# A change to a kernel

A Trainium2 kernel in raw Bass. Each change is traced through the code before it is run; then its result is given, and at the end why.

## The inputs

From the reference program:

~~~python
kernel_name = 'mk_gnn_preln_d1_gnn_r8_5e6148'
~~~

The reference program's inputs, by name, type and shape:

~~~text
x: float32 [12500, 32]
src: int32 [400000]
dst: int32 [400000]
edge_attr_16: float32 [400000, 16]
edge_type_8: int32 [400000]
node_type_4: int32 [12500]
L0_gnn_hetero_w: float32 [4, 32, 32]
L0_gnn_hetero_b: float32 [4, 32]
L0_gnn_edge_type_emb: float32 [8, 16]
L0_gnn_edge_attr_w: float32 [16, 16]
L0_gnn_att_w: float32 [96, 1]
L0_gnn_lin_w: float32 [48, 32]
~~~

## The kernel

This version passes the check below. Parts that the changes do not touch are left out, as marked.

~~~python
import concourse.bass as bass
from concourse import mybir
from contextlib import ExitStack
N_NODES = 12500
N_EDGES = 400000
F_IN = 32
F_EDGE = 16
N_NODE_TYPES = 4
N_EDGE_TYPES = 8
SLOPE = 0.2
P = 128
EPP = N_EDGES // P
NPP = -(-N_NODES // P)
N_PAD = P * NPP
T = 25
CHUNKS = EPP // T
U = 5
ITERS = CHUNKS // U
TURN = T // 5
AHEAD = 2
BLOCK = 5
BPC = T // BLOCK
N_BLOCKS = N_EDGES // BLOCK
NO_ROWS = 10
DIGITS = (98, 4, 4, 8, 8)
DIGIT_AT = (0, 98, 102, 106, 114)
KD = sum(DIGITS)
LO = 128
PICK_T = 4
PICKS = -(-T // PICK_T)
PART_AT = (0, 12, 24, T)
TS = (2, 2, 2, 2, 2)
TS_BEFORE = (0, 2, 4, 6, 8)
TS_ITER = sum(TS)
TSM = max(TS)
SEL = CHUNKS * TSM
G = 5
TG = T // G
YW = F_IN + 2
NG = 7
GN = NPP // NG
VW = F_IN + 1
RW = F_IN + 3
META = 2 * T + 1
BIG = 3.0e38
OUT_OF = -float(2 ** 126)
ROUND = 12582912.0
N7 = 7
NODE_ITERS = NPP // N7
WARM_UP = 14
MB = N7 * N_NODE_TYPES
def gnn_kernel(nc, x, meta, dst_rows, dst_tmajor, type_tmajor, sel_src, row_edges, row_last, edge_attr_t, node_type,
               hetero_wT, hetero_bT, edge_type_emb, edge_attr_w, att_w, lin_w, out):
    fp32, bf16, i32 = mybir.dt.float32, mybir.dt.bfloat16, mybir.dt.int32
    ALU, ACT, AX = mybir.AluOpType, mybir.ActivationFunctionType, mybir.AxisListType
    ds = bass.ds
    table_dram = nc.dram_tensor("table_dram", (N_PAD, YW), fp32, kind="Internal").ap()
    digit_dram = nc.dram_tensor("digit_dram", (len(DIGITS), CHUNKS, T * P), bf16, kind="Internal").ap()
    score_dram = nc.dram_tensor("score_dram", (N_PAD,), fp32, kind="Internal").ap()
    sel_code_dram = nc.dram_tensor("sel_code_dram", (CHUNKS, TSM * P), mybir.dt.float16, kind="Internal").ap()
    rows_dram = nc.dram_tensor("rows_dram", (N_EDGES + N_PAD * BLOCK, RW), fp32, kind="Internal").ap()
# ... lines 62 to 66 left out
    with ctx:
        def sb(name, shape, dt=fp32):
            return ctx.enter_context(nc.sbuf_tensor(name, shape, dt))
        def sem(name):
            return ctx.enter_context(nc.semaphore(name))
# ... lines 72 to 99 left out
        table = node_buf[:, 0:NPP * YW].rearrange("p (n f) -> p n f", f=YW)
        def in_node_buf(at, shape, parts=P):
            size = shape[0] * shape[1]
            return node_buf[0:parts, at:at + size].rearrange("p (a b) -> p a b", b=shape[1])
# ... lines 104 to 124 left out
        meta_sb = [sb(f"meta{u}", [P, META], i32) for u in range(U)]
        attr_sb = [sb(f"attr{u}", [G * F_EDGE, TG * P]) for u in range(U)]
        hib_sb = [sb(f"hib{u}", [P, T * P], bf16) for u in range(U)]
        gath = [sb(f"gath{u}", [P, T, YW]) for u in range(U)]
        rows = [sb(f"rows{u}", [P, T, RW]) for u in range(U)]
        onehot = sb("onehot", [P, -(-EPP // 2)])
        onehot_last = sb("onehot_last", [P, (T - PART_AT[2]) * P])
        digit_i = node_buf[:, 0:EPP].bitcast(i32)
        digit_b = [onehot[:].bitcast(bf16)[:, 0:EPP], *(b[:, 0:EPP] for b in hib_sb[1:])]
        type_i = h[:].rearrange("p n f -> p (n f)")[:, 0:EPP].bitcast(i32)
        eae_s = in_node_buf(0, [2, TG * P // 2], G * F_EDGE)
        eae = in_node_buf(TG * P, [2, TG * P // 2], G * F_EDGE)
        dstc = [sb(f"dstc{u}", [P, T + 1]) for u in range(U)]
        hic = [sb(f"hic{u}", [P, BPC]) for u in range(U)]
        loc = [sb(f"loc{u}", [P, BPC]) for u in range(U)]
        sign_hi = hi_f[:, 0:BPC * P // 2].bitcast(bf16).rearrange("p (t m) -> p t m", m=P)
        sign_lo = hi_f[:, BPC * P // 2:BPC * (P + NPP) // 2].bitcast(bf16).rearrange("p (t m) -> p t m", m=NPP)
        pen = sb("pen", [P, T])
        dscore = sb("dscore", [P, T])
        msg = in_node_buf(2 * TG * P, [T, VW])
        alpha = sb("alpha", [P, T])
        mrun = sb("mrun", [P, T + 1])
        args = sb("args", [P, 2, T])
        wts = sb("wts", [P, 2, T])
        terms = in_node_buf(2 * TG * P + T * VW, [VW, T + 1])
        keep = sb("keep", [P, VW, T + 1])
        sums = sb("sums", [P, VW, T + 1])
        sel_code = sb("sel_code", [P, SEL], mybir.dt.float16)
        sel_node = sb("sel_node", [P, SEL])
        code_sb = [dst_f[:, (NG + u) * (TSM * P // 2):(NG + u + 1) * (TSM * P // 2)].bitcast(mybir.dt.float16)
                   for u in range(U)]
        sel_onehot = dst_f[:, 0:NG * TSM * P // 2].bitcast(bf16).rearrange("p (g e) -> p g e", g=NG)
        onehot_parts = [onehot[:, 0:PART_AT[1] * P], dst_f[:, NG * TSM * P // 2 + U * TSM * P // 2:][:, 0:PART_AT[1] * P], onehot_last[:]]
        sel_mask = sb("sel_mask", [P, TSM, GN])
        sel_prod = h[:].rearrange("p n f -> p (n f)")[:, T * NPP:T * NPP + VW * GN].rearrange("p (f n) -> p f n", n=GN)
        table_group = [table[:, g * GN:(g + 1) * GN, 0:VW].rearrange("p n f -> p f n") for g in range(NG)]
        part_rest = [b[:].rearrange("p a b -> p (a b)")[:, 0:VW * GN].rearrange("p (f n) -> p f n", n=GN)
                     for b in (*rows, *hm)]
        def part_of(k, g):
            return parts[:, k, g, :].rearrange("p (f n) -> p f n", n=GN)
# ... lines 165 to 170 left out
        is_last = hm[1][:].rearrange("p a b -> p (a b)")[:, 0:NPP * BLOCK].rearrange("p (n j) -> p n j", j=BLOCK)
        no_rows = gath[0][:].rearrange("p a b -> p (a b)")[:, 0:NO_ROWS * RW].rearrange("p (n f) -> p n f", f=RW)
        sel_tmp = [h[:].rearrange("p n f -> p (n f)")[:, k * 2 * SEL:(k + 1) * 2 * SEL] for k in range(3)]
        differ = sb("differ", [P, P], bf16)
# ... lines 175 to 196 left out
        before_me = sb("before_me", [P, P])
        tile_rows = sb("tile_rows", [P, RW])
        next_row = sb("next_row", [P, 2])
        mg = sb("mg", [P, 8])
        merge_idx = sb("merge_idx", [P, 2], i32)
        def bank(name, n=1):
            return ctx.enter_context(nc.psum_tensor(name, [P, n, 512], fp32))
        ps_attr = bank("ps_attr", 2)
        ps_msg = bank("ps_msg", 2)
        ps_pick = bank("ps_pick", 2)
        ps_misc = bank("ps_misc", 2)
        ps_sel = ps_misc
        ps_signs = ps_msg[:, 1, 2 * G * VW:2 * G * VW + NPP]
        ps_hmT = [ps_attr, ps_pick]
        weights_in = sem("weights_in")
        zeroed = sem("zeroed")
        diag_in = sem("diag_in")
        x_in = sem("x_in")
        dst_in = sem("dst_in")
        consts = sem("consts")
        dve_step = sem("dve_step")
        signs_ready = sem("signs_ready")
        signs_mm = sem("signs_mm")
        signs_summed = sem("signs_summed")
        places_ready = sem("places_ready")
        sign_parts_ready = sem("sign_parts_ready")
# ... lines 223 to 225 left out
        node_b7_ready = sem("node_b7_ready")
        maskT_sb = sem("maskT_sb")
        head_counted = sem("head_counted")
        var_ready = sem("var_ready")
# ... lines 230 to 236 left out
        table_out = sem("table_out")
# ... lines 238 to 253 left out
        sel_mm = sem("sel_mm")
        sel_read = sem("sel_read")
        gather_turns = sem("gather_turns")
        meta_in = [sem(f"meta_in{u}") for u in range(U)]
        attr_in = [sem(f"attr_in{u}") for u in range(U)]
        hib_in = [sem(f"hib_in{u}") for u in range(U)]
        gathered = [sem(f"gathered{u}") for u in range(U)]
        stored = [sem(f"stored{u}") for u in range(U)]
        attr_mm = sem("attr_mm")
        eae_scaled = sem("eae_scaled")
        eae_ready = sem("eae_ready")
        msg_mm = sem("msg_mm")
        msg_added = sem("msg_added")
        onehot_ready = sem("onehot_ready")
        pick_mm = sem("pick_mm")
        picked = sem("picked")
        args_ready = sem("args_ready")
        exp_done = sem("exp_done")
        keep_ready = sem("keep_ready")
        sums_ready = sem("sums_ready")
        rows_sums = sem("rows_sums")
        head_idx_ready = sem("head_idx_ready")
        own_in = sem("own_in")
        tails_in = sem("tails_in")
        mtail_mm = sem("mtail_mm")
        targs_ready = sem("targs_ready")
# ... lines 280 to 310 left out
        def count(n):
            return n + 1
        def selected(i, u):
            return i * TS_ITER + TS_BEFORE[u]
        def start_at_one(eng, *sems):
            for s in sems:
                eng.sem_inc(s, 1)
        def is_unsorted(eng):
            eng.wait_ge(unsorted_ready, 1)
            return eng.value_load(unsorted_i[0:1, 0:1], min_val=0, max_val=1)
        block = ctx.enter_context(nc.Block())
        @block.sync
        def _(sp):
            def load_hib(c, u):
                for k, (n, at) in enumerate(zip(DIGITS, DIGIT_AT)):
                    sp.dma_start(hib_sb[u][at:at + n, :], digit_dram[k, ds(c, 1), :].rearrange("a e -> (a e)")
                                 .partition_broadcast(n)).then_inc(hib_in[u], 16)
            def load_code(c, u):
                sp.dma_start(code_sb[u], sel_code_dram[ds(c, 1), :].rearrange("a e -> (a e)")
                             .partition_broadcast(P)).then_inc(code_in[u], 16)
            def load_attr(c, u):
                sp.dma_start(attr_sb[u][:], edge_attr_t[:, ds(c, 1), :].rearrange("k a m -> k (a m)")).then_inc(
                    attr_in[u], 16)
# ... lines 334 to 378 left out
            with sp.Fori(1, ITERS) as i:
                for u in range(U):
                    sp.wait_ge(sums_ready, count(i * U + u + 1 - U))
                    sp.dma_start(meta_sb[u][:], meta[:, ds(i * U + u, 1), :].rearrange("p a m -> p (a m)")).then_inc(
                        meta_in[u], 16)
# ... lines 384 to 388 left out
            flag = is_unsorted(sp)
            sp.wait_ge(sel_mm, count(ITERS * TS_ITER))
            sp.dma_start(x_sb, x).then_inc(x_in, 16)
            with sp.If(flag < 1):
# ... lines 393 to 481 left out
        def _(act):
# ... lines 483 to 492 left out
            with act.Fori(0, NODE_ITERS // 2) as i:
                for k in range(2):
# ... lines 495 to 497 left out
                    for b, w in enumerate((4 * P, 3 * P)):
                        last = nc.scalar.copy(hmT[k][:, b * 4 * P:b * 4 * P + w], ps_hmT[k][:, b, 0:w])
                    last.then_inc(hmT_sb, 1)
            act.wait_ge(tab_sb, NODE_ITERS + 2)
            for g in range(NG):
# ... lines 503 to 506 left out
            for g in range(NG):
                act.wait_ge(rest_ready, NG + g + 1)
                last = nc.scalar.copy(part_of(2, g), part_rest[g])
            last.then_inc(parts_ready, 1)
            act.wait_ge(parts_ready, 1)
            act.wait_ge(head_counted, 1)
            act.wait_ge(table_out, 16)
            def scale_attr(c):
                act.wait_ge(attr_mm, c + 1)
                act.wait_ge(eae_ready, count(c))
                nc.scalar.mul(eae_s, ps_attr[0:G * F_EDGE, :, 0:TG * P // 2], SLOPE).then_inc(eae_scaled, 1)
            def chunk(i, u, final):
                c = i * U + u
                act.wait_ge(places_ready, c + 1)
                act.wait_ge(signs_mm, count(c))
                for t in range(BPC):
                    nc.scalar.activation(sign_hi[:, t, :], half128[:], ACT.Sign, bias=hic[u][:, t:t + 1],
                                         scale=-1.0)
                    last = nc.scalar.activation(sign_lo[:, t, :], half128[:, 0:NPP], ACT.Sign,
                                                bias=loc[u][:, t:t + 1], scale=-1.0)
                last.then_inc(signs_ready, 1)
                act.wait_ge(args_ready, c + 1)
                nc.scalar.activation(wts[:], args[:], ACT.Exp).then_inc(exp_done, 1)
                act.wait_ge(stored[u], i * 16 + 1)
                nc.scalar.copy(rows[u][:, :, VW], mrun[:, 1:T + 1])
                nc.scalar.copy(rows[u][:, :, VW + 1], dstc[u][:, 1:T + 1])
                act.wait_ge(exp_done, c + 1)
                act.wait_ge(sums_ready, count(c))
                nc.scalar.copy(keep[:, :, 1:T + 1], wts[:, 1:2, :].broadcast_to([P, VW, T])).then_inc(
                    keep_ready, 1)
                if not final:
                    scale_attr(c + 1)
                act.wait_ge(sums_ready, count(c + 1))
                nc.scalar.copy(rows[u][:, :, 0:VW], sums[:, :, 1:T + 1].rearrange("p f t -> p t f")).then_inc(
                    rows_sums, 1)
                act.wait_ge(rows_sums, count(c + 1))
                act.dma_start(rows_pm[:, ds(c * T, T), :], rows[u][:]).then_inc(stored[u], 16)
# ... lines 544 to 560 left out
        def _(pe):
            pe.sem_inc(tab_mm, 2)
            start_at_one(pe, pick_mm, msg_mm, sel_mm, signs_mm)
            pe.wait_ge(weights_in, 9 * 16)
            nc.tensor.matmul(ps_misc[:, 0, 0:YW], het_wT[:], scores_w[:], start=True, stop=True)
# ... lines 566 to 571 left out
            def transposes(n, k):
                pe.wait_ge(hm_ready, n + 1)
                if not isinstance(n, int) or n:
                    pe.wait_ge(hmT_sb, n)
                    pe.wait_ge(maskT_sb, n)
                nc.tensor.transpose(ps_msg[0:MB, k, 0:P], hmask[k][:], ident[:])
                for j in range(N7):
                    last = nc.tensor.transpose(ps_hmT[k][:, j // 4, j % 4 * P:(j % 4 + 1) * P], hm[k][:, j, :],
                                               ident[:])
                last.then_inc(hmT_mm, 1)
            def products(n, k):
                pe.wait_ge(hmT_sb, count(n + 1))
                pe.wait_ge(maskT_sb, count(n + 1))
                pe.wait_ge(tab_sb, n + 1)
                nc.tensor.matmul(ps_misc[:, k, 0:N7 * YW], maskT[k][:], node_b7[:].rearrange("p a b -> p (a b)"),
                                 start=True, stop=False)
                for j in range(N7):
                    last = nc.tensor.matmul(ps_misc[:, k, j * YW:(j + 1) * YW], hmT[k][:, j * P:(j + 1) * P],
                                            node_w[:], start=False, stop=(j == N7 - 1))
                last.then_inc(tab_mm, 1)
            pe.wait_ge(zeros_ready, 1)
            pe.wait_ge(dev_ready, 1)
            zeros = sums[:].rearrange("p f t -> p (f t)").bitcast(bf16)
            for _ in range(WARM_UP):
                nc.tensor.matmul(ps_pick[:, 0, 0:512], zeros[:, 0:P], zeros[:, 0:512], start=True, stop=True)
            transposes(0, 0)
            with pe.Fori(0, NODE_ITERS // 2 - 1) as i:
# ... lines 599 to 609 left out
            pe.wait_ge(diag_in, 3 * G * 16)
            def select(i, u, j):
                pe.wait_ge(sel_onehot_ready if j else sel_first_ready, i * U + u + 1)
                pe.wait_ge(sel_read, count(selected(i, u) + (j - 1 if j > 1 else 0)))
                for g in range(NG):
                    for k in range(3):
                        last = nc.tensor.matmul(ps_sel[:, j % 2, 0:VW * GN], sel_onehot[:, g, j * P:(j + 1) * P],
                                                parts[:, k, g, :], start=(g == 0 and k == 0),
                                                stop=(g == NG - 1 and k == 2))
                last.then_inc(sel_mm, 1)
            def dst_scores(c, g):
                pe.wait_ge(onehot_ready, c + 1)
                pe.wait_ge(picked, count(c * PICKS + (g - 1 if g else 0)))
                for t in range(g * PICK_T, min(T, (g + 1) * PICK_T)):
                    j = t - g * PICK_T
                    k = t // PART_AT[1]
                    at = (t - PART_AT[k]) * P
                    last = nc.tensor.matmul(ps_pick[:, g % 2, j * LO:(j + 1) * LO],
                                            onehot_parts[k][0:KD, at:at + P], s_dst[0:KD, :],
                                            start=True, stop=True)
                last.then_inc(pick_mm, 1)
            def attr_product(i, u):
                pe.wait_ge(attr_in[u], (i + 1) * 16)
                for b in range(2):
                    last = nc.tensor.matmul(ps_attr[0:G * F_EDGE, b, 0:TG * P // 2], attr_w[:],
                                            attr_sb[u][:, b * (TG * P // 2):(b + 1) * (TG * P // 2)],
                                            start=True, stop=True)
                last.then_inc(attr_mm, 1)
            def chunk(i, u, final):
                c = i * U + u
                after = (i if u < U - 1 else i + 1, (u + 1) % U)
                dst_scores(c, 0)
                dst_scores(c, 1)
                if not final:
                    select(*after, 0)
                dst_scores(c, 2)
                dst_scores(c, 3)
                pe.wait_ge(eae_ready, count(c + 1))
                if not final:
                    attr_product(*after)
                pe.wait_ge(msg_added, count(c))
                pe.wait_ge(signs_summed, count(c + 1))
                eae_flat = eae.rearrange("k a b -> k (a b)")
                for g in range(TG):
                    last = nc.tensor.matmul(ps_msg[:, g // 3, g % 3 * G * VW:(g % 3 + 1) * G * VW],
                                            eae_flat[:, g * P:(g + 1) * P], msg_w[:], start=True, stop=True)
                last.then_inc(msg_mm, 1)
                for g in range(4, PICKS):
                    dst_scores(c, g)
                if not final:
                    select(*after, 1)
                pe.wait_ge(signs_ready, c + 1)
                pe.wait_ge(msg_added, count(c + 1))
                for t in range(BPC):
                    last = nc.tensor.matmul(ps_signs, sign_hi[:, t, :], sign_lo[:, t, :], start=(t == 0),
                                            stop=(t == BPC - 1))
                last.then_inc(signs_mm, 1)
            attr_product(0, 0)
            pe.wait_ge(parts_ready, 1)
            for j in range(TS[0]):
                select(0, 0, j)
            with pe.Fori(0, ITERS - 1) as i:
                for u in range(U):
                    chunk(i, u, False)
            for u in range(U):
                chunk(ITERS - 1, u, u == U - 1)
            pe.wait_ge(sign_parts_ready, 1)
            for k in range(3):
                last = nc.tensor.matmul(ps_misc[:, 1, 0:NPP], differ[:], sign_parts[:, k, :], start=(k == 0),
                                        stop=(k == 2))
            last.then_inc(differ_mm, 1)
            flag = is_unsorted(pe)
            with pe.If(flag < 1):
# ... lines 683 to 692 left out
                    pe.wait_ge(merge_keys, t + 1)
                    nc.tensor.transpose(ps_misc[:, 0, 0:P], mtail[:], ident[:])
                    nc.tensor.transpose(ps_misc[:, 0, P:2 * P], contrib[:], ident[:]).then_inc(merge_keys_mm, 1)
                    pe.wait_ge(merge_exp, t + 1)
                    nc.tensor.transpose(ps_misc[:, 1, 0:P], wtail[:], ident[:]).then_inc(merge_wT_mm, 1)
                    pe.wait_ge(merge_wT_sb, t + 1)
                    nc.tensor.matmul(ps_misc[:, 1, 2 * P:2 * P + VW], wtailT[:], tile_rows[:, 0:VW], start=True,
                                     stop=True).then_inc(merge_sum_mm, 1)
        @block.vector
        def _(dve):
            v = nc.vector
            dve.sem_inc(tab_sb, 2)
            start_at_one(dve, maskT_sb, eae_ready, signs_summed, picked, msg_added, sums_ready, sel_read)
            steps = [0]
            def done(ins, at=0):
                steps[0] += 1
                ins.then_inc(dve_step, 1)
                dve.wait_ge(dve_step, at + steps[0])
            def step(ins):
                steps[0] += 1
                ins.then_inc(dve_step, 1)
                return steps[0]
            def need(k, at):
                dve.wait_ge(dve_step, at + k)
            def stage(own_steps):
                taken = [0]
                def stage_done(ins, at=0):
                    taken[0] += 1
                    ins.then_inc(own_steps, 1)
                    dve.wait_ge(own_steps, at + taken[0])
                return stage_done
            def dst_first(u):
                return dstc[u][:, 1:T + 1].rearrange("p (a b) -> p a b", b=BLOCK)[:, :, 0]
            placed = [0]
            def place(n, i, u, at=0):
                if n == 0:
                    dve.wait_ge(meta_in[u], (i + 1) * 16)
                    placed[0] = step(v.tensor_copy(dstc[u][:], meta_sb[u][:, T:2 * T + 1]))
                    return
                need(placed[0], at)
                if n == 1:
                    placed[0] = step(v.tensor_scalar(hic[u][:], dst_first(u), 1.0 / NPP, 0.5 / NPP - 0.5,
                                                     ALU.mult, ALU.add))
                elif n == 2:
                    placed[0] = step(v.tensor_scalar(hic[u][:], hic[u][:], ROUND, ROUND, ALU.add, ALU.subtract))
                else:
                    v.scalar_tensor_tensor(loc[u][:], hic[u][:], -float(NPP), dst_first(u), ALU.mult,
                                           ALU.add).then_inc(places_ready, 1)
            v.memset(keep[:, :, 0:1], 0.0)
            v.memset(sums[:], 0.0).then_inc(zeros_ready, 1)
            v.memset(sign_sums[:], 0.0)
            v.memset(no_rows[:, :, 0:VW], 0.0)
            v.memset(no_rows[:, :, VW:VW + 1], -BIG)
            v.memset(no_rows[:, :, VW + 1:RW], -1.0).then_inc(node_rows_ready, 1)
            v.memset(ps_signs, 0.0)
            done(v.memset(mrun[:], 0.0))
            dve.wait_ge(weights_in, 9 * 16)
            v.tensor_copy(het_bT7[:], het_bT[:].unsqueeze(1).broadcast_to([F_IN, N7, N_NODE_TYPES])).then_inc(
                node_b7_ready, 1)
            dve.wait_ge(x_in, 32)
            sq = table[:, :, 0:F_IN]
            done(v.tensor_reduce(stat[:, 0, :], x_sb, AX.X, ALU.add))
            done(v.tensor_scalar(stat[:, 1, :], stat[:, 0, :], 1.0 / F_IN, None, ALU.mult))
            done(v.tensor_tensor(h[:], x_sb, stat[:, 1, :].unsqueeze(2).broadcast_to([P, NPP, F_IN]), ALU.subtract))
            done(v.tensor_tensor(sq, h[:], h[:], ALU.mult))
            done(v.tensor_reduce(stat[:, 0, :], sq, AX.X, ALU.add))
            v.tensor_scalar(stat[:, 2, :], stat[:, 0, :], 1.0 / F_IN, 1e-5, ALU.mult, ALU.add).then_inc(var_ready, 1)
            done(v.tensor_copy(ntype_f[:], ntype[:]))
            dve.wait_ge(consts, 12)
            done(v.tensor_tensor(tmask[:], ntype_f[:].unsqueeze(2).broadcast_to([P, NPP, N_NODE_TYPES]),
                                 types8[:, 0:N_NODE_TYPES].unsqueeze(1).broadcast_to([P, NPP, N_NODE_TYPES]),
                                 ALU.is_equal))
            dve.wait_ge(dev_ready, 1)
            done(v.reciprocal(stat[:, 0, :], stat[:, 3, :]))
            done(v.scalar_tensor_tensor(h[:], h[:], 0.0, stat[:, 0, :].unsqueeze(2).broadcast_to([P, NPP, F_IN]),
                                        ALU.max, ALU.mult))
            done(v.tensor_scalar(group_sel[:], group_row[:], 0.0, None, ALU.is_ge))
            done(v.scalar_tensor_tensor(group_sel[:], group_row[:], float(N_NODE_TYPES - 1), group_sel[:], ALU.is_le,
                                        ALU.mult))
            dve.wait_ge(node_w_sb, 1)
            v.tensor_tensor(node_b7[:], node_b[:].unsqueeze(1).broadcast_to([MB, N7, YW]),
                            group_sel[:].unsqueeze(2).broadcast_to([MB, N7, YW]), ALU.mult).then_inc(node_b7_ready, 1)
            def by_type(n, k):
                v.tensor_tensor(hm[k][:].rearrange("p n (k f) -> p n k f", f=F_IN),
                                h[:, ds(n * N7, N7), :].unsqueeze(2).broadcast_to([P, N7, N_NODE_TYPES, F_IN]),
                                tmask[:, ds(n * N7, N7), :].unsqueeze(3).broadcast_to([P, N7, N_NODE_TYPES, F_IN]),
                                ALU.mult)
                v.tensor_copy(hmask[k][:].rearrange("p (n k) -> p n k", k=N_NODE_TYPES),
                              tmask[:, ds(n * N7, N7), :]).then_inc(hm_ready, 1)
            def from_psum(n, k):
                dve.wait_ge(hmT_mm, n + 1)
                dve.wait_ge(tab_mm, n + 1)
                v.tensor_copy(maskT[k][:], ps_msg[0:MB, k, 0:P]).then_inc(maskT_sb, 1)
            def table_rows(n, k):
                dve.wait_ge(tab_mm, n + 3)
                v.tensor_scalar(table[:, ds(n * N7, N7), :],
                                ps_misc[:, k, 0:N7 * YW].rearrange("p (n f) -> p n f", f=YW), 1.0, None,
                                ALU.mult).then_inc(tab_sb, 1)
# ... lines 791 to 801 left out
            def div98(to, src):
                done(v.tensor_scalar(to, src, 1.0 / NPP, 0.5 / NPP - 0.5, ALU.mult, ALU.add))
                done(v.tensor_scalar(to, to, ROUND, ROUND, ALU.add, ALU.subtract))
# ... lines 805 to 816 left out
            dve.wait_ge(table_out, 16)
            for k, (shift, mask) in enumerate(((7, 127), (5, 3), (3, 3), (0, 7))):
                done(v.tensor_scalar(digit_i, dst_i, shift, mask, ALU.logical_shift_right, ALU.bitwise_and))
                v.tensor_copy(digit_b[k], digit_i).then_inc(digit_ready, 1)
# ... lines 821 to 893 left out
            done(v.scalar_tensor_tensor(contrib[:], rlast[:], redge[:, 0:1], contrib[:], ALU.is_equal, ALU.mult))
            def select_onehots(u, tiles, ready):
                for g in range(NG):
                    last = v.tensor_scalar(sel_onehot[:, g, tiles], code_sb[u][:, tiles], part_group[:, g:g + 1],
                                           None, ALU.is_equal)
                last.then_inc(ready, 1)
            def select_first(i, u):
                c = i * U + u
                dve.wait_ge(code_in[u], (i + 1) * 16)
                if not isinstance(c, int) or c:
                    dve.wait_ge(sel_mm, count(selected(i, u) - TS[u - 1] + 1))
                select_onehots(u, slice(0, P), sel_first_ready)
            def select_others(i, u):
                c = i * U + u
                dve.wait_ge(sel_mm, count(selected(i, u)))
                select_onehots(u, slice(P, TS[u] * P), sel_onehot_ready)
                return step(v.tensor_tensor(sel_mask[:], sel_node[:, ds(c * TSM, TSM)].unsqueeze(2).broadcast_to(
                    [P, TSM, GN]), free98[:, 0:GN].unsqueeze(1).broadcast_to([P, TSM, GN]), ALU.is_equal))
            def take_product(i, u, j):
                dve.wait_ge(sel_mm, count(selected(i, u) + j + 1))
                v.tensor_tensor(sel_prod, ps_sel[:, j % 2, 0:VW * GN].rearrange("p (f n) -> p f n", n=GN),
                                sel_mask[:, j:j + 1, :].broadcast_to([P, VW, GN]), ALU.mult).then_inc(sel_read, 1)
            def take_sum(i, u, j):
                dve.wait_ge(sel_read, count(selected(i, u) + j + 1))
                return step(v.tensor_reduce(gath[u][:, T - 1 - j, 0:VW], sel_prod, AX.X, ALU.add))
            def picks(c, g):
                dve.wait_ge(pick_mm, count(c * PICKS + g + 1))
                tiles = slice(g * PICK_T, min(T, (g + 1) * PICK_T))
                n = tiles.stop - tiles.start
                v.tensor_reduce(dscore[:, tiles], ps_pick[:, g % 2, 0:n * LO].rearrange("p (t m) -> p t m", m=LO),
                                AX.X, ALU.max).then_inc(picked, 1)
            def sum_signs(c):
                dve.wait_ge(signs_mm, count(c))
                dve.wait_ge(signs_summed, count(c))
                v.tensor_tensor(sign_sums[:], sign_sums[:], ps_signs, ALU.add).then_inc(signs_summed, 1)
            def dst_onehot(i, u):
                dve.wait_ge(hib_in[u], (i + 1) * 16 * len(DIGITS))
                for k, part_of_it in enumerate(onehot_parts):
                    tiles = slice(PART_AT[k] * P, PART_AT[k + 1] * P)
                    last = v.tensor_scalar(part_of_it[0:KD, :], hib_sb[u][0:KD, tiles], row_code[0:KD, :], None,
                                           ALU.is_equal)
                last.then_inc(onehot_ready, 1)
            def chunk(i, u, at, final):
                c = i * U + u
                after = (i if u < U - 1 else i + 1, (u + 1) % U)
                k_pen = step(v.tensor_tensor(pen[:], dstc[u][:, 1:T + 1], dstc[u][:, 0:T], ALU.is_equal))
                picks(c, 0)
                need(k_pen, at)
                step(v.tensor_scalar(pen[:], pen[:], BIG, BIG, ALU.mult, ALU.subtract))
                picks(c, 1)
                sum_signs(c)
                dve.wait_ge(eae_scaled, c + 1)
                dve.wait_ge(msg_mm, count(c))
                v.tensor_tensor(eae, eae_s, ps_attr[0:G * F_EDGE, :, 0:TG * P // 2], ALU.max).then_inc(
                    eae_ready, 1)
                if not final:
                    k_sel = select_others(*after)
                    need(k_sel, at)
                    take_product(*after, 0)
                picks(c, 2)
                if not final:
                    take_sum(*after, 0)
                    if not isinstance(i, int) or c + 2 < CHUNKS:
                        select_first(i if u < U - 2 else i + 1, (u + 2) % U)
                for g in range(3, PICKS):
                    picks(c, g)
                if not final:
                    dst_onehot(*after)
                dve.wait_ge(gathered[u], (i + 1) * (16 * (T - TS[u])))
                dve.wait_ge(msg_mm, count(c + 1))
                v.tensor_tensor(msg[:, 0:3 * G, :], gath[u][:, 0:3 * G, 0:VW],
                                ps_msg[:, 0, 0:3 * G * VW].rearrange("p (t f) -> p t f", f=VW), ALU.add)
                v.tensor_tensor(msg[:, 3 * G:T, :], gath[u][:, 3 * G:T, 0:VW],
                                ps_msg[:, 1, 0:2 * G * VW].rearrange("p (t f) -> p t f", f=VW),
                                ALU.add).then_inc(msg_added, 1)
                step(v.tensor_copy(mrun[:, 0:1], mrun[:, T:T + 1]))
                dve.wait_ge(msg_added, count(c + 1))
                dve.wait_ge(picked, count((c + 1) * PICKS))
                k = step(v.tensor_tensor(alpha[:], msg[:, :, F_IN], dscore[:], ALU.add))
                need(k, at)
                k = step(v.scalar_tensor_tensor(alpha[:], alpha[:], SLOPE, alpha[:], ALU.mult, ALU.max))
                need(k, at)
                k = step(v.tensor_tensor_scan(mrun[:, 1:T + 1], pen[:], alpha[:], mrun[:, 0:1], ALU.add, ALU.max))
                if not final:
                    place(0, *after, at)
                need(k, at)
                k = step(v.tensor_tensor(args[:, 1, :], mrun[:, 0:T], pen[:], ALU.add))
                v.tensor_tensor(args[:, 0, :], alpha[:], mrun[:, 1:T + 1], ALU.subtract)
                need(k, at)
                v.tensor_tensor(args[:, 1, :], args[:, 1, :], mrun[:, 1:T + 1], ALU.subtract).then_inc(
                    args_ready, 1)
                if not final:
                    place(1, *after, at)
                dve.wait_ge(sums_ready, count(c))
                v.tensor_copy(terms[:, :, 0:1], sums[:, :, T:T + 1])
                if not final:
                    place(2, *after, at)
                if not final:
                    place(3, *after, at)
                dve.wait_ge(exp_done, c + 1)
                v.tensor_copy(terms[:, F_IN, 1:T + 1], wts[:, 0, :])
                k = step(v.tensor_tensor(terms[:, 0:F_IN, 1:T + 1].rearrange("p f t -> p t f"), msg[:, :, 0:F_IN],
                                         wts[:, 0, :].unsqueeze(2).broadcast_to([P, T, F_IN]), ALU.mult))
                dve.wait_ge(keep_ready, c + 1)
                dve.wait_ge(rows_sums, count(c))
                need(k, at)
                v.tensor_tensor_scan(sums[:].rearrange("p f t -> p (f t)"), keep[:].rearrange("p f t -> p (f t)"),
                                     terms.rearrange("p f t -> p (f t)"), 0.0, ALU.mult,
                                     ALU.add).then_inc(sums_ready, 1)
                if not final:
                    take_product(*after, 1)
                    take_sum(*after, 1)
            dve.wait_ge(table_out, 16)
            select_first(0, 0)
            need(select_others(0, 0), 0)
            dst_onehot(0, 0)
            for j in range(TS[0]):
                take_product(0, 0, j)
                need(take_sum(0, 0, j), 0)
            select_first(0, 1)
            before = steps[0]
            STEPS = U * 12 + TS_ITER
            with dve.Fori(0, ITERS - 1) as i:
                for u in range(U):
                    chunk(i, u, i * STEPS, False)
            assert steps[0] == before + STEPS
            steps[0] = before + STEPS * (ITERS - 1)
            for u in range(U):
                chunk(ITERS - 1, u, 0, u == U - 1)
            sum_signs(CHUNKS)
            dve.wait_ge(signs_summed, count(CHUNKS + 1))
            done(v.tensor_copy(sign_parts[:, 0, :], sign_sums[:]))
            done(v.tensor_tensor(cnt[:], sign_sums[:], sign_parts[:, 0, :], ALU.subtract))
            done(v.tensor_copy(sign_parts[:, 1, :], cnt[:]))
            done(v.tensor_tensor(cnt[:], cnt[:], sign_parts[:, 1, :], ALU.subtract))
            v.tensor_copy(sign_parts[:, 2, :], cnt[:]).then_inc(sign_parts_ready, 1)
            dve.wait_ge(differ_mm, 1)
            done(v.tensor_scalar(fix[:, 0:1], ps_misc[:, 1, NPP - 1:NPP], -0.25, N_BLOCKS / 2 - 1.0, ALU.mult,
                                 ALU.add))
            done(v.scalar_tensor_tensor(fix[:, 0:1], sign_sums[:, NPP - 1:NPP], 0.5, fix[:, 0:1], ALU.mult, ALU.add))
            done(v.tensor_scalar(cnt[:], ps_misc[:, 1, 0:NPP], 0.25, fix[:, 0:1], ALU.mult, ALU.add))
            done(v.tensor_scalar(cnt[:], cnt[:], 0.0, None, ALU.max))
            done(v.tensor_scalar(scale[:, 0, :], node_id[:, 0:NPP], float(N_BLOCKS), None, ALU.add))
# ... lines 1037 to 1040 left out
            with dve.If(flag < 1):
                joined_step = stage(join_step)
                dve.wait_ge(tails_in, 16)
                v.tensor_copy(mtail[:], tails[:, VW:VW + 1].broadcast_to([P, P])).then_inc(head_idx_ready, 1)
                dve.wait_ge(mtail_mm, 1)
                joined_step(v.tensor_tensor(mtail[:], ps_misc[:, 0, 0:P], contrib[:], ALU.mult))
# ... lines 1047 to 1060 left out
            with dve.If(flag >= 1):
# ... lines 1062 to 1064 left out
                STEPS = 14
                with dve.Fori(0, EPP) as t:
                    at = t * STEPS
                    dve.wait_ge(tile_in, t * 32 + 32)
                    merged_step(v.tensor_scalar(mg[:, 0:1], mg[:, 0:1], 1.0, None, ALU.add), at)
# ... lines 1070 to 1076 left out
                    merged_step(v.tensor_scalar(mg[:, 3:4], mg[:, 3:4], -1.0, None, ALU.add), at)
                    v.tensor_copy(mtail[:], mg[:, 3:4].broadcast_to([P, P]))
                    v.tensor_copy(contrib[:], tile_rows[:, VW:VW + 1].broadcast_to([P, P])).then_inc(merge_keys, 1)
                    v.tensor_scalar(merge_idx[:, 0:1], tile_rows[:, VW + 1:RW], float(BLOCK), float(N_EDGES),
                                    ALU.mult, ALU.add).then_inc(merge_idx_ready, 1)
# ... lines 1082 to 1125 left out
def kernel(x, src, dst, edge_attr_16, edge_type_8, node_type_4, L0_gnn_hetero_w, L0_gnn_hetero_b,
# ... lines 1127 to 1134 left out
    before = np.full((P, 1), -1, dst.dtype)
# ... lines 1136 to 1163 left out
    for name in list(arrays):
        arrays[name] = np.ascontiguousarray(arrays[name])
        args.append(nc.dram_tensor(name, arrays[name].shape, mybir.dt.from_np(arrays[name].dtype),
                                   kind="ExternalInput").ap())
    out = nc.dram_tensor("out_dram", (P, NPP, F_IN), mybir.dt.float32, kind="ExternalOutput").ap()
# ... lines 1169 to 1172 left out
~~~

## The check

Each version is built for the chip and then run in the instruction-level simulator with its race detector on. The run must end, and the outputs must be finite and agree with the reference within bounds. A version can fail by a data race, a semaphore race, a deadlock, NaN or inf, wrong values, a read of memory that it has not written, or a refusal by the build. The simulator fills memory that was never written with NaN and refuses most reads of bytes that still belong to an earlier tile.

## Change 1, to the kernel above

~~~diff
--- before.py
+++ after.py
@@ -28,6 +28,7 @@
 LO = 128
 PICK_T = 4
 PICKS = -(-T // PICK_T)
+SIGNS_AFTER = PICKS - 2
 PART_AT = (0, 12, 24, T)
 TS = (2, 2, 2, 2, 2)
 TS_BEFORE = (0, 2, 4, 6, 8)
@@ -141,12 +142,11 @@
         sign_lo = hi_f[:, BPC * P // 2:BPC * (P + NPP) // 2].bitcast(bf16).rearrange("p (t m) -> p t m", m=NPP)
         pen = sb("pen", [P, T])
         dscore = sb("dscore", [P, T])
-        msg = in_node_buf(2 * TG * P, [T, VW])
         alpha = sb("alpha", [P, T])
         mrun = sb("mrun", [P, T + 1])
         args = sb("args", [P, 2, T])
         wts = sb("wts", [P, 2, T])
-        terms = in_node_buf(2 * TG * P + T * VW, [VW, T + 1])
+        terms = in_node_buf(2 * TG * P, [VW, T + 1])
         keep = sb("keep", [P, VW, T + 1])
         sums = sb("sums", [P, VW, T + 1])
         sel_code = sb("sel_code", [P, SEL], mybir.dt.float16)
@@ -206,7 +206,9 @@
         ps_pick = bank("ps_pick", 2)
         ps_misc = bank("ps_misc", 2)
         ps_sel = ps_misc
-        ps_signs = ps_msg[:, 1, 2 * G * VW:2 * G * VW + NPP]
+        ps_signs = ps_pick[:, 1, 0:NPP]
+        msg_parts = [(ps_msg[:, b, 0:n * VW].rearrange("p (t f) -> p t f", f=VW), slice(3 * G * b, 3 * G * b + n))
+                     for b, n in enumerate((3 * G, 2 * G))]
         ps_hmT = [ps_attr, ps_pick]
         weights_in = sem("weights_in")
         zeroed = sem("zeroed")
@@ -264,6 +266,7 @@
         eae_ready = sem("eae_ready")
         msg_mm = sem("msg_mm")
         msg_added = sem("msg_added")
+        msg_used = sem("msg_used")
         onehot_ready = sem("onehot_ready")
         pick_mm = sem("pick_mm")
         picked = sem("picked")
@@ -620,6 +623,8 @@
             def dst_scores(c, g):
                 pe.wait_ge(onehot_ready, c + 1)
                 pe.wait_ge(picked, count(c * PICKS + (g - 1 if g else 0)))
+                if g == 1:
+                    pe.wait_ge(signs_summed, count(c))
                 for t in range(g * PICK_T, min(T, (g + 1) * PICK_T)):
                     j = t - g * PICK_T
                     k = t // PART_AT[1]
@@ -647,8 +652,7 @@
                 pe.wait_ge(eae_ready, count(c + 1))
                 if not final:
                     attr_product(*after)
-                pe.wait_ge(msg_added, count(c))
-                pe.wait_ge(signs_summed, count(c + 1))
+                pe.wait_ge(msg_used, count(c))
                 eae_flat = eae.rearrange("k a b -> k (a b)")
                 for g in range(TG):
                     last = nc.tensor.matmul(ps_msg[:, g // 3, g % 3 * G * VW:(g % 3 + 1) * G * VW],
@@ -656,14 +660,14 @@
                 last.then_inc(msg_mm, 1)
                 for g in range(4, PICKS):
                     dst_scores(c, g)
-                if not final:
-                    select(*after, 1)
                 pe.wait_ge(signs_ready, c + 1)
-                pe.wait_ge(msg_added, count(c + 1))
+                pe.wait_ge(picked, count(c * PICKS + SIGNS_AFTER + 1))
                 for t in range(BPC):
                     last = nc.tensor.matmul(ps_signs, sign_hi[:, t, :], sign_lo[:, t, :], start=(t == 0),
                                             stop=(t == BPC - 1))
                 last.then_inc(signs_mm, 1)
+                if not final:
+                    select(*after, 1)
             attr_product(0, 0)
             pe.wait_ge(parts_ready, 1)
             for j in range(TS[0]):
@@ -702,7 +706,7 @@
         def _(dve):
             v = nc.vector
             dve.sem_inc(tab_sb, 2)
-            start_at_one(dve, maskT_sb, eae_ready, signs_summed, picked, msg_added, sums_ready, sel_read)
+            start_at_one(dve, maskT_sb, eae_ready, signs_summed, picked, msg_added, msg_used, sums_ready, sel_read)
             steps = [0]
             def done(ins, at=0):
                 steps[0] += 1
@@ -744,7 +748,6 @@
             v.memset(no_rows[:, :, 0:VW], 0.0)
             v.memset(no_rows[:, :, VW:VW + 1], -BIG)
             v.memset(no_rows[:, :, VW + 1:RW], -1.0).then_inc(node_rows_ready, 1)
-            v.memset(ps_signs, 0.0)
             done(v.memset(mrun[:], 0.0))
             dve.wait_ge(weights_in, 9 * 16)
             v.tensor_copy(het_bT7[:], het_bT[:].unsqueeze(1).broadcast_to([F_IN, N7, N_NODE_TYPES])).then_inc(
@@ -923,7 +926,7 @@
                 v.tensor_reduce(dscore[:, tiles], ps_pick[:, g % 2, 0:n * LO].rearrange("p (t m) -> p t m", m=LO),
                                 AX.X, ALU.max).then_inc(picked, 1)
             def sum_signs(c):
-                dve.wait_ge(signs_mm, count(c))
+                dve.wait_ge(signs_mm, count(c + 1))
                 dve.wait_ge(signs_summed, count(c))
                 v.tensor_tensor(sign_sums[:], sign_sums[:], ps_signs, ALU.add).then_inc(signs_summed, 1)
             def dst_onehot(i, u):
@@ -941,7 +944,6 @@
                 need(k_pen, at)
                 step(v.tensor_scalar(pen[:], pen[:], BIG, BIG, ALU.mult, ALU.subtract))
                 picks(c, 1)
-                sum_signs(c)
                 dve.wait_ge(eae_scaled, c + 1)
                 dve.wait_ge(msg_mm, count(c))
                 v.tensor_tensor(eae, eae_s, ps_attr[0:G * F_EDGE, :, 0:TG * P // 2], ALU.max).then_inc(
@@ -961,15 +963,15 @@
                     dst_onehot(*after)
                 dve.wait_ge(gathered[u], (i + 1) * (16 * (T - TS[u])))
                 dve.wait_ge(msg_mm, count(c + 1))
-                v.tensor_tensor(msg[:, 0:3 * G, :], gath[u][:, 0:3 * G, 0:VW],
-                                ps_msg[:, 0, 0:3 * G * VW].rearrange("p (t f) -> p t f", f=VW), ALU.add)
-                v.tensor_tensor(msg[:, 3 * G:T, :], gath[u][:, 3 * G:T, 0:VW],
-                                ps_msg[:, 1, 0:2 * G * VW].rearrange("p (t f) -> p t f", f=VW),
-                                ALU.add).then_inc(msg_added, 1)
+                for part_of_it, tiles in msg_parts:
+                    last = v.tensor_tensor(part_of_it, gath[u][:, tiles, 0:VW], part_of_it, ALU.add)
+                last.then_inc(msg_added, 1)
                 step(v.tensor_copy(mrun[:, 0:1], mrun[:, T:T + 1]))
                 dve.wait_ge(msg_added, count(c + 1))
                 dve.wait_ge(picked, count((c + 1) * PICKS))
-                k = step(v.tensor_tensor(alpha[:], msg[:, :, F_IN], dscore[:], ALU.add))
+                for part_of_it, tiles in msg_parts:
+                    last = v.tensor_tensor(alpha[:, tiles], part_of_it[:, :, F_IN], dscore[:, tiles], ALU.add)
+                k = step(last)
                 need(k, at)
                 k = step(v.scalar_tensor_tensor(alpha[:], alpha[:], SLOPE, alpha[:], ALU.mult, ALU.max))
                 need(k, at)
@@ -984,6 +986,7 @@
                     args_ready, 1)
                 if not final:
                     place(1, *after, at)
+                sum_signs(c)
                 dve.wait_ge(sums_ready, count(c))
                 v.tensor_copy(terms[:, :, 0:1], sums[:, :, T:T + 1])
                 if not final:
@@ -992,11 +995,14 @@
                     place(3, *after, at)
                 dve.wait_ge(exp_done, c + 1)
                 v.tensor_copy(terms[:, F_IN, 1:T + 1], wts[:, 0, :])
-                k = step(v.tensor_tensor(terms[:, 0:F_IN, 1:T + 1].rearrange("p f t -> p t f"), msg[:, :, 0:F_IN],
-                                         wts[:, 0, :].unsqueeze(2).broadcast_to([P, T, F_IN]), ALU.mult))
+                for part_of_it, tiles in msg_parts:
+                    last = v.tensor_tensor(terms[:, 0:F_IN, 1 + tiles.start:1 + tiles.stop].rearrange("p f t -> p t f"),
+                                           part_of_it[:, :, 0:F_IN], wts[:, 0, tiles].unsqueeze(2).broadcast_to(
+                                               [P, tiles.stop - tiles.start, F_IN]), ALU.mult)
+                last.then_inc(msg_used, 1)
                 dve.wait_ge(keep_ready, c + 1)
                 dve.wait_ge(rows_sums, count(c))
-                need(k, at)
+                dve.wait_ge(msg_used, count(c + 1))
                 v.tensor_tensor_scan(sums[:].rearrange("p f t -> p (f t)"), keep[:].rearrange("p f t -> p (f t)"),
                                      terms.rearrange("p f t -> p (f t)"), 0.0, ALU.mult,
                                      ALU.add).then_inc(sums_ready, 1)
@@ -1012,7 +1018,7 @@
                 need(take_sum(0, 0, j), 0)
             select_first(0, 1)
             before = steps[0]
-            STEPS = U * 12 + TS_ITER
+            STEPS = U * 11 + TS_ITER
             with dve.Fori(0, ITERS - 1) as i:
                 for u in range(U):
                     chunk(i, u, i * STEPS, False)
@@ -1020,8 +1026,7 @@
             steps[0] = before + STEPS * (ITERS - 1)
             for u in range(U):
                 chunk(ITERS - 1, u, 0, u == U - 1)
-            sum_signs(CHUNKS)
-            dve.wait_ge(signs_summed, count(CHUNKS + 1))
+            dve.wait_ge(signs_summed, count(CHUNKS))
             done(v.tensor_copy(sign_parts[:, 0, :], sign_sums[:]))
             done(v.tensor_tensor(cnt[:], sign_sums[:], sign_parts[:, 0, :], ALU.subtract))
             done(v.tensor_copy(sign_parts[:, 1, :], cnt[:]))
~~~

### Trace

1. Hunks in order.
 - Constant `SIGNS_AFTER = PICKS - 2` = 5.
 - SBUF `msg` goes; `terms` moves from 2105 to 1280 in `node_buf`.
 - `ps_signs` moves from `ps_msg` bank 1 to `ps_pick` bank 1, columns 0:98. `msg_parts` views two `ps_msg` banks.
 - New semaphore `msg_used`.
 - `dst_scores` g == 1 waits on `signs_summed`.
 - The message matmuls wait `msg_used` instead of `msg_added` and `signs_summed`.
 - The sign matmuls wait on `picked`, and `select(*after, 1)` goes behind them.
 - `msg_used` joins `start_at_one`; the `ps_signs` memset goes.
 - `sum_signs(c)` waits `count(c + 1)` and moves behind `place(1)`.
 - The adds run in place in PSUM; alpha and terms are split in two.
 - `msg_used` replaces one step; STEPS uses 11; the closing `sum_signs(CHUNKS)` goes.

2. Names and shapes. `msg_parts` gives b=0, n=15: columns 0:495, tiles 0:15; b=1, n=10: columns 0:330, tiles 15:25. PE writes group g at bank `g // 3`, columns `g % 3 * 165`, so groups 0..2 fill 495 columns of bank 0 and 3..4 fill 330 of bank 1. `part_of_it[:, :, F_IN]` is [P, 15] or [P, 10] and matches `alpha[:, tiles]`. In terms, `1 + tiles.start:1 + tiles.stop` gives 1:16 and 16:26, which covers 1:26. No tile is dropped.

3. Operand legality. The add reads `gath` (SBUF) and `part_of_it` (PSUM), and writes fp32 PSUM. The Trainium skill's PSUM page permits at most one PSUM tensor input to a VectorE instruction, with 4-byte writes. Alpha pairs PSUM with `dscore`, terms pairs PSUM with `wts`; each has one PSUM input. The in-place add has identical input and output patterns with a PSUM operand, so no two-port mode splits it. Legal.

4. Is `ps_pick` bank 1 free when signs are written? PICKS = 7, so bank 1 is used by g = 1, 3, 5. The wait `picked >= count(c * 7 + 6)` is 7 for c = 0: start 1 plus picks 0..5. Pick 5 was the last reader of bank 1; pick 6 reads bank 0. Chunk 1 needs 14: 1 + 7 + 6. The last PE write to the bank, g = 5, precedes on the same queue, where matmuls complete in order. Between readers and the sign group nothing is open.

5. Does something overwrite the signs before they are summed? The next bank 1 write is `dst_scores(c+1, 1)`, guarded by `pe.wait_ge(signs_summed, count(c))` with the new c: for chunk 1 it is 2, being start 1 plus `sum_signs(0)`. Chunk 0 needs 1, met by the start. `dst_scores(c+1, 0)` may run during the sum, but it writes bank 0. Its `start=True` clears bits of bank 0 only, so the five-matmul group in bank 1 keeps its bits; that group is also contiguous on PE. The bank collision suspicion falls away.

6. Can `sum_signs` read too early? It waits `signs_mm >= count(c + 1)` = c + 2: start 1 plus c + 1 groups. At c = 0 the value is 2, the first real group, so the removed memset has no reader left. `sign_sums` is still zeroed by `v.memset(sign_sums[:], 0.0)`, and the RAW on it from one sum to the next is held by `signs_summed >= count(c)`. For CHUNKS = 125 there are 125 sums, and the tail waits 126 = 1 + 125. Each chunk is counted once.

7. `ps_msg` lifetime. PE writes after `msg_used >= count(c)`: chunk 0 needs 1, chunk 1 needs 2. DVE raises it on the second terms multiply, the last reader of both banks, and VectorE is a strict FIFO. Alpha waits `msg_added >= count(c + 1)`, raised by the second add, hence behind both. The prologue's use of these banks by `transposes` and the `maskT` copy closes with `pe.wait_ge(maskT_sb, count(n + 1))` in `products`. During alpha and terms of chunk c, can PE reach its next message matmuls? Only up to the `msg_used` wait. No access meets DVE in these banks.

8. Scan input. The removed `need(k, at)` is replaced by `dve.wait_ge(msg_used, count(c + 1))`, which is c + 2 and cannot be met by the previous chunk's c + 1. The F_IN row copy and column 0 copy precede the incrementing instruction in the FIFO, so `terms` is complete. `wts` is rewritten only after the next `args_ready`, behind this wait.

9. Deadlock question. PE in chunk c: scores 0, 1, select 0, scores 2, 3, attr, messages, scores 4..6, signs, select 1. DVE: picks 0, 1, eae, select_others, product 0, picks 2..6, messages, alpha, args, `sum_signs`, exp, scan, product 1. PE's signs need picks through 5 and `signs_ready`. ACT gives `signs_ready(c)` before it waits on `args_ready(c)`, and needs only `places_ready`, `signs_mm(c-1)` and its own finished chunk c - 1, which ends with `sums_ready(c-1)`. DVE's scan of c - 1 does not need chunk c. So `sum_signs(c)` gets its group without `exp_done(c)`. PE's message matmuls of c need terms of c - 1, earlier on DVE; between the two DVE waits for product 1 of chunk c, and PE issues that select at the end of chunk c - 1, before the message matmuls of c. No cycle.

10. Moved select. `select(*after, 1)` waits `sel_onehot_ready` and `sel_read >= count(selected)`, both settled earlier on DVE. DVE needs its result only in `take_product(*after, 1)` and, next chunk, in `select_others`. `select_first` needs only the first select. The closing x load waits for the final `sel_mm`, which comes no earlier in PE order. The placement of `x_sb` is left out.

11. Step count. Non-final chunk: k_pen, pen, select_others, take_sum, mrun, alpha, alpha, scan, place 0, args, place 1, place 2, take_sum = 13. STEPS / 5 = 11 + 2 = 13, total 65, so the assert holds. The two-part alpha counts once, on the last. The first part is covered, being earlier in the FIFO.

12. `terms` at 1280..2138 starts exactly where `eae` ends (640 + 640 = 1280) and stays inside the area that `msg` and `terms` occupied (1280..2963). All its writers and readers are DVE. PE reads only `eae`. The other lanes of the buffer are untouched. `gather_chunk` is left out; `msg_added` still follows the last read of `gath`, so a release based on it keeps its meaning. One extra semaphore adds little against the 256 on the core, of which some are reserved, though the full total cannot be formed.

13. Weighing: no fault was found. The riskiest new access is the sign group in `ps_pick` bank 1, closed by `pe.wait_ge(picked, count(c * PICKS + SIGNS_AFTER + 1))` on one side and the g == 1 wait on `signs_summed` on the other. The forecast is that the version passes; what remains is unseen users of `msg_added` or `node_buf`.

Verdict before the run: it passes the check (chance of passing: 90 in 100).

### Result

The version passed the check. It also gave the right result on a Trainium2 chip.

## Why change 1 passed

A near version failed with a data race:

~~~text
PsumBankConflict: PSUM bank conflict (core 0): DVE WRITE(ps_attr) and the earlier PE WRITE(ps_attr) both use PSUM bank 1, partitions 0-31, and nothing orders them: the earlier instruction is PE instruction #243 and engine DVE is only synchronized with PE instructions through #241.
Prior Instruction I-2238 :  PE Matmult out=[dt.float32@ps_attr_set+512:[[1024, 80], [1, 320]]] in=[dt.float32@attr0_set+320:[[640, 80], [1, 320]], dt.float32@attr_w_set:[[80, 80], [1, 80]]] start_tensor_calc=True stop_tensor_calc=True tile_size=(128, 128) tile_position=(0, 0)  update:S[attr_mm]++1
[cut]
~~~

From that version to this one (the hunks that bear on the fault; 4 others are left out):

~~~diff
--- before.py
+++ after.py
@@ -206,5 +207,5 @@
         ps_misc = bank("ps_misc", 2)
         ps_sel = ps_misc
-        ps_signs = ps_attr[:, 1, TG * P // 2:TG * P // 2 + NPP]
+        ps_signs = ps_pick[:, 1, 0:NPP]
         msg_parts = [(ps_msg[:, b, 0:n * VW].rearrange("p (t f) -> p t f", f=VW), slice(3 * G * b, 3 * G * b + n))
                      for b, n in enumerate((3 * G, 2 * G))]
@@ -623,4 +624,6 @@
                 pe.wait_ge(onehot_ready, c + 1)
                 pe.wait_ge(picked, count(c * PICKS + (g - 1 if g else 0)))
+                if g == 1:
+                    pe.wait_ge(signs_summed, count(c))
                 for t in range(g * PICK_T, min(T, (g + 1) * PICK_T)):
                     j = t - g * PICK_T
@@ -658,12 +661,12 @@
                 for g in range(4, PICKS):
                     dst_scores(c, g)
-                if not final:
-                    select(*after, 1)
                 pe.wait_ge(signs_ready, c + 1)
-                pe.wait_ge(signs_summed, count(c + 1))
+                pe.wait_ge(picked, count(c * PICKS + SIGNS_AFTER + 1))
                 for t in range(BPC):
                     last = nc.tensor.matmul(ps_signs, sign_hi[:, t, :], sign_lo[:, t, :], start=(t == 0),
                                             stop=(t == BPC - 1))
                 last.then_inc(signs_mm, 1)
+                if not final:
+                    select(*after, 1)
             attr_product(0, 0)
             pe.wait_ge(parts_ready, 1)
@@ -924,5 +927,5 @@
                                 AX.X, ALU.max).then_inc(picked, 1)
             def sum_signs(c):
-                dve.wait_ge(signs_mm, count(c))
+                dve.wait_ge(signs_mm, count(c + 1))
                 dve.wait_ge(signs_summed, count(c))
                 v.tensor_tensor(sign_sums[:], sign_sums[:], ps_signs, ALU.add).then_inc(signs_summed, 1)
@@ -1008,5 +1011,4 @@
                     take_sum(*after, 1)
             dve.wait_ge(table_out, 16)
-            v.memset(ps_signs, 0.0)
             select_first(0, 0)
             need(select_others(0, 0), 0)
~~~

The easiest place to break is the home of `ps_signs`. It now shares bank 1 of `ps_pick` with odd-numbered picks.

Before the sign matmuls, `pe.wait_ge(picked, count(c * PICKS + SIGNS_AFTER + 1))` asks for 7 at c = 0. That is the start value plus picks 0 to 5, and pick 5 is the last reader of that bank. The next writer, `dst_scores` at g = 1, waits `signs_summed` at `count(c)`, so the sum comes first. `sum_signs(c)` waits `signs_mm` at `count(c + 1)`, a real group even at c = 0, so no zeroing memset is needed.

The near version placed `ps_signs` in `ps_attr` bank 1, columns 320 to 417, and zeroed it with `v.memset(ps_signs, 0.0)` after `table_out`. The message names a DVE write of `ps_attr` against a PE matmul from `attr0` that updates `attr_mm`. The DVE write is that memset, the only printed DVE write to `ps_attr` there. The matmul is likely the second one of `attr_product(0, 0)`. Their columns differ, but the bank is the same and no wait orders them. The rule comes from the message and from the Trainium skill's PSUM page: two engines must be ordered per bank and quadrant, not per address. This version has neither the memset nor that shared bank.

The trace in hindsight. The forecast was right. Steps 4 to 6 decided it: the `picked` wait, the g == 1 wait on `signs_summed`, and the first sum that reads a real group, which leaves the removed memset without a reader. Recounted: `picked` 7 and 14, 126 for the tail wait, 13 steps a chunk and 65 a trip, `terms` at 1280 to 2138. Steps 10 and 12 leaned on left-out lines, the placement of `x_sb` and the body of `gather_chunk`. The pass settles, for the simulator, the doubt in step 13 about unseen users of `msg_added` and `node_buf`; the right result on the chip agrees with it.

To carry over. When an accumulator moves into a PSUM bank that another engine's work also uses, check every access to it, its one-time initialisation included, for a wait against each access of the other engine to that whole bank, even at disjoint columns.
